# A change to a kernel

A Trainium2 kernel in raw Bass. Each change is traced through the code before it is run; then its result is given, and at the end why.

## The inputs

From the reference program:

~~~python
kernel_name = 'mk_cond_resid_d2_seqx_r8_a81c6f'
~~~

The reference program's inputs, by name, type and shape:

~~~text
x: float32 [128, 32, 128]
cond_8: float32 [128, 8]
L0_cond_skill_gate: float32 [8, 128, 512]
L0_cond_skill_up: float32 [8, 128, 512]
L0_cond_skill_down: float32 [8, 512, 128]
L0_cond_shared_gate: float32 [128, 512]
L0_cond_shared_up: float32 [128, 512]
L0_cond_shared_down: float32 [512, 128]
L1_cond_W_base: float32 [128, 128]
L1_cond_b_base: float32 [128]
L1_cond_As: float32 [8, 16, 128]
L1_cond_Bs: float32 [8, 128, 16]
~~~

## The kernel

This version passes the check below.

~~~python
from contextlib import ExitStack
import numpy as np
import concourse.bass as bass
from concourse import mybir
P = 128
B, S, H, I = 128, 32, 128, 512
E, K = 8, 2
R, LORA_SCALE = 16, 2.0
NUM_MOE_LAYERS = 12
T = 16
N = T * S
TILES = B // T
FIRST = 3
NB = I // P
GU = 2 * I
WC = GU + NB * H
NC = 3
CH = WC // NC
WARM = 10
MARK = 5
SETS = 4
PAIRS = 2
ROWS = {"s": T, "f": T, "h": T // 2, "q": T // 4}
STEPS = {"s": NB, "f": NB, "h": NB // 2, "q": NB // 4}
FULLS, HALVES, QUARTERS = 12, 7, 8
HALF_AT = FULLS * T
QUARTER_AT = HALF_AT + HALVES * T // 2
SLOTS = QUARTER_AT + QUARTERS * T // 4
QUANTA = SLOTS // (T // 4)
ROUTED = "h" "fq" "fh" "fq" "fhq" "fh" "fq" "fh" "fq" "fhq" "fh" "fq" "fq"
UNITS = len(ROUTED)
KINDS = "s" * FIRST + ROUTED + "s" * (TILES - FIRST)
ALL = len(KINDS)
LATE = FIRST + UNITS
BEGIN = [sum(STEPS[k] for k in KINDS[:v]) for v in range(ALL + 1)]
FLOW = [(v, j) for v in range(ALL) for j in range(STEPS[KINDS[v]])]
EARLY = BEGIN[FIRST]
def nth(v):
    return KINDS[:v].count(KINDS[v])
def slot_of(v):
    return {"f": T * nth(v), "h": HALF_AT + T // 2 * nth(v), "q": QUARTER_AT + T // 4 * nth(v)}[KINDS[v]]
def tile_of(v):
    return nth(v)
def split_plan():
    due = []
    for v in range(FIRST, LATE):
        first = BEGIN[v]
        last = {"f": (first - 2, first, first + 1), "h": (first - 2, first - 1, first),
                "q": (first - 2, first - 2, first - 1)}[KINDS[v]]
        due += [(last[c], v, c) for c in range(NC)]
    plan = {}
    room = [1.0] * len(FLOW)
    for last, v, c in sorted(due, reverse=True):
        by_pool = KINDS[v] == "q" and c == NC - 1
        at = last
        while not by_pool and room[at] < 1.0:
            at -= 1
        if not by_pool:
            room[at] -= 1.0
        plan.setdefault(at, []).append((v, c))
    return {at: sorted(chunks) for at, chunks in plan.items()}
SPLITS = split_plan()
FINISH = {BEGIN[v + 1] + (1 if v >= LATE - 2 else 2): v for v in range(ALL - 1)}
C_TRI, C_ONE, C_STEP, C_TRI8, C_CEIL, C_TILE, C_OWN, C_B, C_IOTA, C_ID, C_END = np.cumsum(
    [0, P, P, 7 * E, E * E, E // 2, UNITS, 2 * UNITS, 1, SLOTS, P]).tolist()
C_EARLY = C_IOTA + E
def constants():
    c = np.zeros((P, C_END), np.float32)
    i = np.arange(P)
    c[:, C_TRI:C_ONE] = i[:, None] < i[None, :]
    c[:, C_ID:C_END] = np.eye(P)
    c[:, C_ONE:C_STEP] = 1.0
    c[:, C_IOTA:C_ID] = np.arange(SLOTS)
    c[:, C_B] = i
    full, half, quarter = T * np.arange(E) + 12, T // 2 * np.arange(2 * E) + 4, T // 4 * np.arange(4 * E)
    c[:, C_STEP:C_TRI8] = np.concatenate([full, half, quarter])
    e = np.arange(E)
    c[:, C_TRI8:C_CEIL] = (e[None, :] < e[:, None]).reshape(1, -1)
    c[:, C_CEIL:C_TILE] = 2 * np.arange(E // 2)
    slot = np.array([slot_of(v) for v in range(FIRST, LATE)])
    kind = np.array(list(ROUTED))
    c[:, C_TILE:C_OWN] = slot / T
    at_half = np.where(kind == "f", np.where(slot == HALF_AT - T, slot // 8 + 1, QUANTA), slot // 8)
    c[:, C_OWN:C_B:2] = QUANTA // 2 - 1 - at_half
    c[:, C_OWN + 1:C_B:2] = np.where(kind == "q", QUANTA - 1 - slot // 4, -1)
    return c
def moe_lora_kernel(nc, xT, cond, condT, skill_w, shared_w, lora_w, bias, const, outT):
    f32, f32r = mybir.dt.float32, mybir.dt.float32r
    i32, u32 = mybir.dt.int32, mybir.dt.uint32
    ALU, ACT, AX = mybir.AluOpType, mybir.ActivationFunctionType, mybir.AxisListType
    ENG = mybir.EngineType
    ds = bass.ds
    with ExitStack() as ctx:
        def sb(name, shape, dt=f32):
            return ctx.enter_context(nc.sbuf_tensor(name, shape, dt))
        def raw_and_low(name):
            at = nc.sbuf_base
            low = sb(f"{name}_lo", [P, WC], f32r)
            return nc.alloc_sbuf_tensor_at(f"{name}_raw", [P, WC], f32, offset=at), low
        def bank(name):
            return ctx.enter_context(nc.psum_tensor(name, [P, N], f32))
        def sem(name):
            return ctx.enter_context(nc.semaphore(name))
        acc = sb("acc", [P, B * S])
        x_hl = sb("x_hl", [P, 2, B * S], f32r)
        y = sb("y", [P, SLOTS * S])
        w_hi = [sb(f"w_hi{i}", [P, WC], f32r) for i in range(SETS)]
        w_raw, w_lo = zip(*(raw_and_low(f"w{i}") for i in range(SETS)))
        sh_hi = sb("sh_hi", [P, WC], f32r)
        sh_raw, sh_lo = raw_and_low("sh")
        xg = {k: [sb(f"xg_{k}{i}", [P, 2, ROWS[k] * S], f32r) for i in range(2)] for k in "fhq"}
        g = [sb(f"g{i}", [P, N]) for i in range(NB)]
        a_hi = [sb(f"a_hi{j}", [P, N], f32r) for j in range(NB)]
        a_lo = [sb(f"a_lo{j}", [P, N], f32r) for j in range(NB)]
        lora_raw = sb("lora_raw", [P, 3 * P])
        lora_hi = sb("lora_hi", [P, 3 * P], f32r)
        lora_lo = sb("lora_lo", [P, 3 * P], f32r)
        bias_sb = sb("bias_sb", [P, 1])
        cond_er = sb("cond_er", [P, B])
        pair = [sb(f"pair{i}", [P, N]) for i in range(PAIRS)]
        z_hi, z_lo = [w_hi[i][:, 0:N] for i in range(2)], [w_lo[i][:, 0:N] for i in range(2)]
        h_hi, h_lo = w_hi[2][:, 0:N], w_lo[2][:, 0:N]
        h_last = y[:, 0:N]
        M, O, A = 7 * E * E, 3 * E * E, 2 * E * UNITS
        more = y[:, 0:M].rearrange("p (e t) -> p e t", e=E)
        before = y[:, M:M + O].rearrange("p (k e f) -> p k e f", k=3, e=E)
        own = y[0:1, M + O:M + O + A].rearrange("p (u k e) -> p u k e", k=2, e=E)
        past = y[0:1, M + O + A:M + O + A + UNITS * (3 * E - 1)].rearrange("p (u e) -> p u e", u=UNITS)
        const_sb = sb("const_sb", [P, C_END])
        logits = sb("logits", [P, E])
        negmax = sb("negmax", [P, 2])
        expd = sb("expd", [P, E])
        expsum = sb("expsum", [P, 2])
        gelu_unused = sb("gelu_unused", [P, 1])
        probs = sb("probs", [P, E])
        top = sb("top", [P, 8])
        top_i = sb("top_i", [P, 8], u32)
        top_f = sb("top_f", [P, K])
        hot = sb("hot", [P, K, E])
        chosen = sb("chosen", [P, E])
        topsum = sb("topsum", [P, 2])
        wn = sb("wn", [P, 3, K])
        w_rep = sb("w_rep", [P, 2, K, P], f32r)
        b_rep = sb("b_rep", [P, P], f32r)
        pos_rep = sb("pos_rep", [P, K, P], f32r)
        ident = sb("ident", [P, P], f32r)
        whole = sb("whole", [P, 3, E])
        quanta = sb("quanta", [P, E])
        pairs = sb("pairs", [P, E // 2])
        odd_pairs = sb("odd_pairs", [P, 1])
        past_full = sb("past_full", [P, E])
        less_half = sb("less_half", [P, E])
        to_half = sb("to_half", [P, E])
        to_quarter = sb("to_quarter", [P, E])
        moved_quarter = sb("moved_quarter", [P, E])
        moved = sb("moved", [P, E])
        at_full = sb("at_full", [P, E])
        place_k = sb("place_k", [P, K, E])
        pos = sb("pos", [P, K])
        expert_f = sb("expert_f", [1, UNITS])
        at_slot = sb("at_slot", [P, K, SLOTS], f32r)
        w_slot = sb("w_slot", [P, SLOTS])
        expert_i = sb("expert_i", [1, 32], i32)
        slot_i = sb("slot_i", [1, SLOTS], i32)
        pos_i = sb("pos_i", [1, B, K], i32)
        G = [bank("G0"), bank("G1")]
        U = [bank("U0"), bank("U1")]
        D = [bank("D0"), bank("D1")]
        HB, OB = bank("HB"), bank("OB")
        POS = SLOTS
        def small(k, n=1):
            return D[0][:, k * E:(k + n) * E]
        both, starts, odd_total = small(0), small(1, 3).rearrange("p (k e) -> p k e", k=3), small(4)[:, 0:1]
        rest, after_half, moved_half, place = small(5), small(6), small(7), small(8)
        half_shift, quarter_shift, numbers = small(9), small(10), small(11)
        owner = small(12, 2).rearrange("p (k e) -> p k e", k=2)
        tri = small(E + 8, E).rearrange("p (e f) -> p e f", f=E)
        cond_in, const_in, const_rest_in = sem("cond_in"), sem("const_in"), sem("const_rest_in")
        x0_in, shared_in = sem("x0_in"), [sem(f"shared{k}_in") for k in range(NC)]
        x_in = [sem(f"x{t}_in") for t in range(1, TILES)]
        lora_in, bias_in, cond_er_in = sem("lora_in"), sem("bias_in"), sem("cond_er_in")
        raw_in = [sem(f"raw{i}_in") for i in range(SETS)]
        warm_ready, negmax_ready, exp_done = sem("warm_ready"), sem("negmax_ready"), sem("exp_done")
        chosen_ready, counts_done, pos_ready = sem("chosen_ready"), sem("counts_done"), sem("pos_ready")
        weights_ready, w_rep_done, rep_ready = sem("weights_ready"), sem("w_rep_done"), sem("rep_ready")
        expert_ready, slots_ready = sem("expert_ready"), sem("slots_ready")
        tables_done, tables_ready = sem("tables_done"), sem("tables_ready")
        sh_hi_done, sh_lo_done = sem("sh_hi_done"), [sem(f"sh_lo{k}_done") for k in range(NC)]
        x_hi_done, x0_lo_done, x_lo_done = sem("x_hi_done"), sem("x0_lo_done"), sem("x_lo_done")
        lora_ready, lora_hi_done, lora_split = sem("lora_ready"), sem("lora_hi_done"), sem("lora_split")
        whi_done = [sem(f"whi{c}_done") for c in range(NC)]
        wlo_done = [sem(f"wlo{c}_done") for c in range(NC)]
        quarter_wlo_done = sem("quarter_wlo_done")
        gathered = {k: sem(f"gathered_{k}") for k in "fhq"}
        gate_done, up_done, down_done = sem("gate_done"), sem("up_done"), sem("down_done")
        gelu_done, mul_done = sem("gelu_done"), sem("mul_done")
        ahi_done, alo_done = sem("ahi_done"), sem("alo_done")
        y_done = sem("y_done")
        pair_done, pairs_added = sem("pair_done"), sem("pairs_added")
        zhi_done, zlo_done = sem("zhi_done"), sem("zlo_done")
        h_done, hw_done = sem("h_done"), sem("hw_done")
        hhi_done, hlo_done = sem("hhi_done"), sem("hlo_done")
        o_done, out_ready, stored = sem("o_done"), sem("out_ready"), sem("stored")
        dve_step = sem("dve_step")
        block = ctx.enter_context(nc.Block())
        def cols(t, n=N):
            return slice(t * n, (t + 1) * n)
        def chunk(k):
            return slice(k * CH, (k + 1) * CH)
        def w_set(v):
            return (v - FIRST) % SETS
        def weights(v):
            return (sh_hi, sh_lo) if KINDS[v] == "s" else (w_hi[w_set(v)], w_lo[w_set(v)])
        def before_quarters(v):
            return v - FIRST - KINDS[:v].count("q")
        @block.sync
        def _(sp):
            sp.dma_start(logits[:], cond).then_inc(cond_in, 16)
            def load_shared(k):
                sp.dma_start(sh_raw[:, chunk(k)], shared_w[:, chunk(k)]).then_inc(shared_in[k], 16)
            sp.dma_start(acc[:, 0:N], xT[:, 0:N]).then_inc(x0_in, 16)
            sp.dma_start(const_sb[:, 0:C_EARLY], const[:, 0:C_EARLY]).then_inc(const_in, 16)
            load_shared(1)
            load_shared(2)
            for t in range(1, TILES):
                sp.dma_start(acc[:, cols(t)], xT[:, cols(t)]).then_inc(x_in[t - 1], 16)
            sp.dma_start(const_sb[:, C_EARLY:], const[:, C_EARLY:]).then_inc(const_rest_in, 16)
            def fetch(v):
                if v - SETS >= FIRST:
                    sp.wait_ge(down_done, v - SETS + 1)
                e = sp.value_load(expert_i[0:1, v - FIRST:v - FIRST + 1], min_val=0, max_val=E - 1)
                sp.dma_start(w_raw[w_set(v)][:], skill_w[ds(e, 1)].rearrange("e p c -> p (e c)")
                             ).then_inc(raw_in[w_set(v)], 16)
            sp.wait_ge(expert_ready, 1)
            for v in range(FIRST, FIRST + SETS):
                fetch(v)
            sp.dma_start(lora_raw[:], lora_w).then_inc(lora_in, 16)
            sp.dma_start(bias_sb[:], bias).then_inc(bias_in, 16)
            for r in range(R):
                sp.dma_start(cond_er[r:P:R, :], condT).then_inc(cond_er_in, 16)
            for v in range(FIRST + SETS, LATE):
                fetch(v)
            for t in range(TILES):
                sp.wait_ge(out_ready, t + 1)
                sp.dma_start(outT[:, cols(t)], acc[:, cols(t)]).then_inc(stored, 16)
            sp.wait_ge(stored, 16 * TILES)
        @block.tensor
        def _(pe):
            def product(out, lhs, rhs, start, stop):
                pe.matmul(out, lhs[0], rhs[0], start=start, stop=False)
                pe.matmul(out, lhs[0], rhs[1], start=False, stop=False)
                return pe.matmul(out, lhs[1], rhs[0], start=False, stop=stop)
            def first_product(w, rhs):
                pe.wait_ge(x_hi_done, 1)
                pe.wait_ge(sh_hi_done, 1)
                pe.matmul(G[0][:], w[0][:, 0:P], rhs[0], start=True, stop=False)
                pe.wait_ge(x0_lo_done, 1)
                pe.matmul(G[0][:], w[0][:, 0:P], rhs[1], start=False, stop=False)
                pe.wait_ge(sh_lo_done[0], 1)
                return pe.matmul(G[0][:], w[1][:, 0:P], rhs[0], start=False, stop=True)
            def gate_and_up(q):
                v, j = FLOW[q]
                kind, w = KINDS[v], weights(v)
                blocks, n = NB // STEPS[kind], ROWS[kind] * S
                if kind == "s":
                    rhs = tuple(x_hl[:, k, cols(tile_of(v))] for k in range(2))
                    if j == 0 and 0 < v < FIRST:
                        pe.wait_ge(x_hi_done, v + 1)
                        pe.wait_ge(x_lo_done, v)
                    if v == 0 and j == 2:
                        pe.wait_ge(sh_lo_done[1], 1)
                else:
                    x = xg[kind][nth(v) % 2]
                    rhs = (x[:, 0, :], x[:, 1, :])
                    if j == 0:
                        pe.wait_ge(gathered[kind], nth(v) + 1)
                        pe.wait_ge(wlo_done[0], v - FIRST + 1)
                    if blocks * (j + 1) > NB // 2:
                        pe.wait_ge(wlo_done[1], v - FIRST + 1)
                if q >= 2:
                    pe.wait_ge(gelu_done, q - 1)
                if q == 0:
                    last = first_product(w, rhs)
                else:
                    for i in range(blocks):
                        c = 2 * (blocks * j + i) * P
                        last = product(G[q % 2][:, i * n:(i + 1) * n], (w[0][:, c:c + P], w[1][:, c:c + P]),
                                       rhs, True, True)
                last.then_inc(gate_done, 1)
                if q == 0:
                    count_products()
                if q >= 2:
                    pe.wait_ge(alo_done if q < EARLY + 2 else mul_done, q - 1)
                for i in range(blocks):
                    c = 2 * (blocks * j + i) * P + P
                    last = product(U[q % 2][:, i * n:(i + 1) * n], (w[0][:, c:c + P], w[1][:, c:c + P]),
                                   rhs, True, True)
                last.then_inc(up_done, 1)
            def down(q):
                v, j = FLOW[q]
                kind, w = KINDS[v], weights(v)
                blocks, n = NB // STEPS[kind], ROWS[kind] * S
                if j == 0:
                    if v >= 2:
                        pe.wait_ge(y_done, v - 1)
                    if v == 0:
                        pe.wait_ge(sh_lo_done[2], 1)
                    if v == 1:
                        pe.wait_ge(slots_ready, 1)
                    if kind == "q":
                        pe.wait_ge(quarter_wlo_done, nth(v) + 1)
                    elif kind != "s":
                        pe.wait_ge(wlo_done[2], before_quarters(v) + 1)
                pe.wait_ge(alo_done, q + 1)
                for i in range(blocks):
                    b = blocks * j + i
                    c = slice(GU + b * H, GU + (b + 1) * H)
                    last = product(D[(v + 1) % 2][:, 0:n], (w[0][:, c], w[1][:, c]),
                                   (a_hi[q % NB][:, i * n:(i + 1) * n], a_lo[q % NB][:, i * n:(i + 1) * n]),
                                   start=b == 0, stop=b == NB - 1)
                if j == STEPS[kind] - 1:
                    last.then_inc(down_done, 1)
            lora = [(lora_hi[:, k * P:(k + 1) * P], lora_lo[:, k * P:(k + 1) * P]) for k in range(3)]
            def lora_in_products(t):
                pe.wait_ge(zlo_done, t + 1)
                if t > 0:
                    pe.wait_ge(hlo_done, t)
                z = (z_hi[t % 2], z_lo[t % 2])
                product(HB[:], lora[0], z, True, True).then_inc(h_done, 1)
                if t > 0:
                    pe.wait_ge(out_ready, t)
                product(OB[:], lora[1], z, True, False)
            def lora_out_product(t):
                pe.wait_ge(hlo_done, t + 1)
                product(OB[:], lora[2], (h_hi, h_lo), False, True).then_inc(o_done, 1)
            def count_products():
                pe.wait_ge(const_in, 16)
                pe.wait_ge(chosen_ready, 1)
                pe.matmul(HB[:, 0:E], const_sb[:, C_TRI:C_ONE], chosen[:], start=True, stop=True)
                pe.matmul(HB[:, E:2 * E], const_sb[:, C_ONE:C_STEP], chosen[:], start=True, stop=True
                          ).then_inc(counts_done, 1)
            def table_products():
                pe.wait_ge(slots_ready, 1)
                pe.wait_ge(rep_ready, 1)
                for k in range(K):
                    for part in range(2):
                        pe.matmul(OB[:, 0:SLOTS], w_rep[:, part, k, :], at_slot[:, k, :],
                                  start=k + part == 0, stop=k + part == K)
                for k in range(K):
                    pe.matmul(HB[:, 0:SLOTS], b_rep[:], at_slot[:, k, :], start=k == 0, stop=k == K - 1)
                for k in range(K):
                    last = pe.matmul((HB, OB)[k][:, POS:POS + B], pos_rep[:, k, :], ident[:],
                                     start=True, stop=True)
                last.then_inc(tables_done, 1)
            pe.wait_ge(warm_ready, 1)
            for _ in range(WARM):
                pe.matmul(OB[:, 0:P], g[3][:, 0:P], g[3][:, 0:P], start=True, stop=True)
            for q in range(BEGIN[LATE + 1] + 2):
                gate_and_up(q)
                if q >= 2:
                    down(q - 2)
                if q == BEGIN[1] + 2:
                    table_products()
            pe.wait_ge(lora_split, 1)
            for q in range(BEGIN[LATE + 1] + 2, len(FLOW), 2):
                t = (q - BEGIN[LATE + 1]) // 2 - 1
                gate_and_up(q)
                down(q - 2)
                if t < 6:
                    lora_in_products(t)
                gate_and_up(q + 1)
                down(q - 1)
                if t < 6:
                    lora_out_product(t)
            down(len(FLOW) - 2)
            down(len(FLOW) - 1)
            lora_in_products(6)
            last = acc[:, cols(7)]
            pe.wait_ge(y_done, ALL)
            pe.matmul(G[0][:], lora_raw[:, 0:P], last, start=True, stop=True).then_inc(h_done, 1)
            pe.matmul(U[0][:], lora_raw[:, P:2 * P], last, start=True, stop=False)
            lora_out_product(6)
            pe.wait_ge(hw_done, 8)
            pe.matmul(U[0][:], lora_raw[:, 2 * P:3 * P], h_last, start=False, stop=True).then_inc(o_done, 1)
        @block.scalar
        def _(act):
            act.dma_start(sh_raw[:, chunk(0)], shared_w[:, chunk(0)]).then_inc(shared_in[0], 16)
            act.wait_ge(negmax_ready, 1)
            act.activation(expd[:], logits[:], ACT.Exp, bias=negmax[:, 1:2], scale=1.0,
                           accum_out=expsum[:, 0:1]).then_inc(exp_done, 1)
            def split_x(t):
                act.wait_ge(x0_in if t == 0 else x_in[t - 1], 16)
                act.activation(x_hl[:, 0, cols(t)], acc[:, cols(t)], ACT.Copy).then_inc(x_hi_done, 1)
            split_x(0)
            for k in range(NC):
                act.wait_ge(shared_in[k], 16)
                act.activation(sh_hi[:, chunk(k)], sh_raw[:, chunk(k)], ACT.Copy).then_inc(sh_hi_done, 1)
                if k == 0:
                    act.activation(gelu_unused[:], negmax[:, 1:2], ACT.Gelu_apprx_tanh)
            def split_weights(v, k):
                if k == 0:
                    act.wait_ge(raw_in[w_set(v)], 16 * ((v - FIRST) // SETS) + 16)
                i = w_set(v)
                act.activation(w_hi[i][:, chunk(k)], w_raw[i][:, chunk(k)], ACT.Copy
                               ).then_inc(whi_done[k], 1)
            def gelu(q):
                act.wait_ge(gate_done, q + 1)
                if q >= NB:
                    act.wait_ge(alo_done, q - NB + 1)
                act.activation(g[q % NB][:], G[q % 2][:], ACT.Gelu_apprx_tanh).then_inc(gelu_done, 1)
            def high_part(q):
                act.wait_ge(mul_done, q + 1)
                act.activation(a_hi[q % NB][:], U[q % 2][:] if q < EARLY else g[q % NB][:], ACT.Copy
                               ).then_inc(ahi_done, 1)
            def tables():
                act.wait_ge(tables_done, 1)
                act.activation(slot_i[:], HB[0:1, 0:SLOTS], ACT.Copy, scale=float(S))
                act.activation(pos_i[:, :, 0], HB[0:1, POS:POS + B], ACT.Copy, scale=float(S))
                act.activation(pos_i[:, :, 1], OB[0:1, POS:POS + B], ACT.Copy, scale=float(S)
                               ).then_inc(tables_ready, 1)
            def split_lora():
                act.wait_ge(lora_ready, 1)
                act.activation(lora_hi[:], lora_raw[:], ACT.Copy).then_inc(lora_hi_done, 1)
            def split_z(t):
                act.wait_ge(pairs_added, t + 1)
                if t >= FIRST:
                    act.wait_ge(y_done, t + UNITS + 1)
                if t > 1:
                    act.wait_ge(h_done, t - 1)
                    act.wait_ge(o_done, t - 1)
                act.activation(z_hi[t % 2], acc[:, cols(t)], ACT.Copy).then_inc(zhi_done, 1)
            def split_h(t):
                act.wait_ge(hw_done, t + 1)
                if t > 0:
                    act.wait_ge(o_done, t)
                act.activation(h_hi, HB[:], ACT.Copy).then_inc(hhi_done, 1)
            def output(t, o_bank):
                act.wait_ge(o_done, t + 1)
                act.activation(acc[:, cols(t)], o_bank[:], ACT.Identity, bias=bias_sb[:, 0:1], scale=1.0
                               ).then_inc(out_ready, 1)
            for q in range(EARLY):
                gelu(q)
                for t in (2 * q + 1, 2 * q + 2):
                    if t < TILES:
                        split_x(t)
                if q == BEGIN[1] + 3:
                    tables()
                for v, k in SPLITS.get(q, ()):
                    split_weights(v, k)
                high_part(q)
            for q in range(EARLY, BEGIN[LATE + 1]):
                gelu(q)
                if q > EARLY:
                    high_part(q - 1)
                for v, k in SPLITS.get(q, ()):
                    split_weights(v, k)
                if q == BEGIN[LATE]:
                    split_lora()
            act.wait_ge(bias_in, 16)
            for q in range(BEGIN[LATE + 1], len(FLOW), 2):
                t = (q - BEGIN[LATE + 1]) // 2 - 1
                gelu(q)
                high_part(q - 1)
                if 0 <= t < 6:
                    split_h(t)
                if t == 6:
                    split_z(6)
                gelu(q + 1)
                high_part(q)
                if t < 5:
                    split_z(t + 1)
                if 0 <= t < 6:
                    output(t, OB)
            high_part(len(FLOW) - 1)
            split_h(6)
            output(6, OB)
            output(7, U[0])
        @block.vector
        def _(dve):
            count = [0]
            def step(instruction):
                count[0] += 1
                instruction.then_inc(dve_step, 1)
                return count[0]
            def seen(n):
                dve.wait_ge(dve_step, n)
            dve.memset(g[3][:], 1.0).then_inc(warm_ready, 1)
            dve.wait_ge(cond_in, 16)
            seen(step(dve.reduce_max(negmax[:, 0:1], logits[:], AX.X)))
            dve.tensor_scalar(negmax[:, 1:2], negmax[:, 0:1], -1.0, None, ALU.mult).then_inc(negmax_ready, 1)
            dve.wait_ge(exp_done, 1)
            seen(step(dve.reciprocal(expsum[:, 1:2], expsum[:, 0:1])))
            seen(step(dve.tensor_scalar(probs[:], expd[:], expsum[:, 1:2], None, ALU.mult)))
            seen(step(dve.max(top[:], probs[:])))
            found = step(dve.max_index(top_i[:], top[:], probs[:]))
            summed = step(dve.tensor_tensor(topsum[:, 0:1], top[:, 0:1], top[:, 1:2], ALU.add))
            seen(found)
            index = step(dve.tensor_copy(top_f[:], top_i[:, 0:K]))
            seen(summed)
            inverted = step(dve.reciprocal(topsum[:, 1:2], topsum[:, 0:1]))
            dve.wait_ge(x_hi_done, 1)
            dve.tensor_tensor(x_hl[:, 1, 0:N], acc[:, 0:N], x_hl[:, 0, 0:N].bitcast(f32), ALU.subtract
                              ).then_inc(x0_lo_done, 1)
            dve.wait_ge(sh_hi_done, 1)
            dve.tensor_tensor(sh_lo[:, chunk(0)], sh_raw[:, chunk(0)], sh_hi[:, chunk(0)].bitcast(f32),
                              ALU.subtract).then_inc(sh_lo_done[0], 1)
            dve.wait_ge(const_in, 16)
            seen(index)
            marked = step(dve.tensor_tensor(
                hot[:], const_sb[:, C_IOTA:C_IOTA + E].unsqueeze(1).to_broadcast([P, K, E]),
                top_f[:].unsqueeze(2).to_broadcast([P, K, E]), ALU.is_equal))
            seen(inverted)
            normal = step(dve.tensor_scalar(wn[:, 0, :], top[:, 0:K], topsum[:, 1:2], None, ALU.mult))
            seen(marked)
            dve.tensor_tensor(chosen[:], hot[:, 0, :], hot[:, 1, :], ALU.add).then_inc(chosen_ready, 1)
            seen(normal)
            scale = 1.0 / NUM_MOE_LAYERS
            partly = step(dve.tensor_scalar(wn[:, 1, :], wn[:, 0, :], 1.0 - scale, None, ALU.mult))
            seen(partly)
            dve.scalar_tensor_tensor(wn[:, 2, :], wn[:, 0, :], scale, wn[:, 1, :], ALU.mult, ALU.add
                                     ).then_inc(weights_ready, 1)
            rank, length = HB[:, 0:E], HB[:, E:2 * E]
            full, half, odd = whole[:, 0], whole[:, 1], whole[:, 2]
            start, half_at, odd_at = starts[:, 0], starts[:, 1], starts[:, 2]
            def count_units():
                step(dve.tensor_copy(tri, const_sb[:, C_TRI8:C_CEIL].rearrange("p (e f) -> p e f", f=E)))
                step(dve.tensor_scalar(numbers, const_sb[:, C_IOTA:C_IOTA + E], float(1 - E), None, ALU.add))
                dve.wait_ge(counts_done, 1)
                seen(step(dve.tensor_tensor(
                    more, length.unsqueeze(2).to_broadcast([P, E, 7 * E]),
                    const_sb[:, C_STEP:C_TRI8].unsqueeze(1).to_broadcast([P, E, 7 * E]), ALU.is_gt)))
                step(dve.reduce_sum(full, more[:, :, 0:E], AX.X))
                halved = step(dve.reduce_sum(both, more[:, :, E:3 * E], AX.X))
                counted = step(dve.reduce_sum(quanta[:], more[:, :, 3 * E:7 * E], AX.X))
                seen(halved)
                step(dve.scalar_tensor_tensor(half, full, -2.0, both, ALU.mult, ALU.add))
                step(dve.scalar_tensor_tensor(rest, full, -float(T), rank, ALU.mult, ALU.add))
                seen(counted)
                step(dve.scalar_tensor_tensor(odd, both, -2.0, quanta[:], ALU.mult, ALU.add))
            def order_units():
                seen(count[0])
                step(dve.reduce_sum(odd_total, odd, AX.X))
                seen(step(dve.tensor_tensor(
                    before, tri.unsqueeze(1).to_broadcast([P, 3, E, E]),
                    whole[:].unsqueeze(2).to_broadcast([P, 3, E, E]), ALU.mult)))
                step(dve.reduce_sum(starts, before, AX.X))
                seen(step(dve.tensor_tensor(
                    pairs[:], const_sb[:, C_CEIL:C_TILE], odd_total.to_broadcast([P, E // 2]), ALU.is_lt)))
                seen(step(dve.reduce_sum(odd_pairs[:], pairs[:], AX.X)))
                step(dve.tensor_scalar(half_at, half_at, odd_pairs[:], None, ALU.add))
            def compare_units():
                seen(count[0])
                step(dve.tensor_tensor(
                    own, const_sb[0:1, C_OWN:C_B].rearrange("p (u k) -> p u k", k=2).unsqueeze(3)
                    .to_broadcast([1, UNITS, 2, E]),
                    starts[0:1, 1:3].unsqueeze(1).to_broadcast([1, UNITS, 2, E]), ALU.is_equal))
                step(dve.tensor_tensor(
                    owner[0:1], numbers[0:1].unsqueeze(1).to_broadcast([1, 2, E]), whole[0:1, 1:3], ALU.mult))
                step(dve.tensor_tensor(
                    past[:, :, 0:E - 1], const_sb[0:1, C_TILE:C_OWN].unsqueeze(2).to_broadcast([1, UNITS, E - 1]),
                    start[0:1, 1:E].unsqueeze(1).to_broadcast([1, UNITS, E - 1]), ALU.is_ge))
            def name_experts():
                seen(count[0])
                seen(step(dve.tensor_tensor(
                    past[:, :, E - 1:].rearrange("p u (k e) -> p u k e", k=2), own,
                    owner[0:1].unsqueeze(1).to_broadcast([1, UNITS, 2, E]), ALU.mult)))
                seen(step(dve.reduce_sum(expert_f[:], past, AX.X)))
                dve.tensor_copy(expert_i[:, 0:UNITS], expert_f[:]).then_inc(expert_ready, 1)
            def place_rows():
                seen(count[0])
                fulls = step(dve.tensor_tensor(past_full[:], start, full, ALU.add))
                less = step(dve.tensor_tensor(less_half[:], half_at, half, ALU.subtract))
                step(dve.scalar_tensor_tensor(after_half, half, -float(T // 2), rest, ALU.mult, ALU.add))
                seen(fulls)
                shifted = step(dve.scalar_tensor_tensor(half_shift, past_full[:], 2.0, half_at, ALU.mult, ALU.add))
                seen(less)
                turned = step(dve.scalar_tensor_tensor(quarter_shift, less_half[:], 2.0, odd_at, ALU.mult, ALU.subtract))
                seen(shifted)
                step(dve.tensor_scalar(to_half[:], half_shift, -float(T // 2), float(SLOTS - T // 2),
                                       ALU.mult, ALU.add))
                seen(turned)
                seen(step(dve.tensor_scalar(to_quarter[:], quarter_shift, float(T // 4), float(T // 4),
                                            ALU.mult, ALU.add)))
                step(dve.scalar_tensor_tensor(moved_half, rest, 0.0, to_half[:], ALU.is_ge, ALU.mult))
                seen(step(dve.scalar_tensor_tensor(moved_quarter[:], after_half, 0.0, to_quarter[:],
                                                   ALU.is_ge, ALU.mult)))
                seen(step(dve.tensor_tensor(moved[:], moved_half, moved_quarter[:], ALU.add)))
                seen(step(dve.scalar_tensor_tensor(at_full[:], start, float(T), moved[:], ALU.mult, ALU.add)))
                seen(step(dve.tensor_tensor(place, rank, at_full[:], ALU.add)))
                seen(step(dve.tensor_tensor(
                    place_k[:], hot[:], place.unsqueeze(1).to_broadcast([P, K, E]), ALU.mult)))
                dve.reduce_sum(pos[:], place_k[:], AX.X).then_inc(pos_ready, 1)
            def split_weights(v, k):
                dve.wait_ge(whi_done[k], v - FIRST + 1)
                i = w_set(v)
                dve.tensor_tensor(w_lo[i][:, chunk(k)], w_raw[i][:, chunk(k)],
                                  w_hi[i][:, chunk(k)].bitcast(f32), ALU.subtract).then_inc(wlo_done[k], 1)
            def multiply(q):
                dve.wait_ge(gelu_done, q + 1)
                dve.wait_ge(up_done, q + 1)
                dve.tensor_tensor(U[q % 2][:] if q < EARLY else g[q % NB][:], g[q % NB][:], U[q % 2][:], ALU.mult
                                  ).then_inc(mul_done, 1)
            def low_part(q):
                dve.wait_ge(ahi_done, q + 1)
                dve.tensor_tensor(a_lo[q % NB][:], U[q % 2][:] if q < EARLY else g[q % NB][:],
                                  a_hi[q % NB][:].bitcast(f32), ALU.subtract).then_inc(alo_done, 1)
            def finish(v, added=0):
                dve.wait_ge(down_done, v + 1)
                bank = D[(v + 1) % 2]
                if KINDS[v] == "s":
                    t = cols(tile_of(v))
                    if added:
                        dve.wait_ge(pairs_added, added)
                    dve.tensor_tensor(acc[:, t], bank[:], acc[:, t], ALU.add).then_inc(y_done, 1)
                else:
                    m, slot = ROWS[KINDS[v]], slot_of(v)
                    dve.tensor_tensor(y[:, slot * S:(slot + m) * S].rearrange("p (b s) -> p b s", s=S),
                                      bank[:, 0:m * S].rearrange("p (b s) -> p b s", s=S),
                                      w_slot[:, slot:slot + m].unsqueeze(2).to_broadcast([P, m, S]),
                                      ALU.mult).then_inc(y_done, 1)
            def add_pairs(t, finished=0):
                dve.wait_ge(pair_done, t + 1)
                if finished:
                    dve.wait_ge(y_done, finished)
                dve.tensor_tensor(acc[:, cols(t)], acc[:, cols(t)], pair[t % PAIRS][:], ALU.add
                                  ).then_inc(pairs_added, 1)
            def split_z(t):
                dve.wait_ge(zhi_done, t + 1)
                dve.tensor_tensor(z_lo[t % 2], acc[:, cols(t)], z_hi[t % 2].bitcast(f32), ALU.subtract
                                  ).then_inc(zlo_done, 1)
            def weigh_h(t, h_bank, out):
                dve.wait_ge(h_done, t + 1)
                dve.tensor_tensor(out.rearrange("p (b s) -> p b s", s=S),
                                  h_bank[:].rearrange("p (b s) -> p b s", s=S),
                                  cond_er[:, t * T:(t + 1) * T].unsqueeze(2).to_broadcast([P, T, S]),
                                  ALU.mult).then_inc(hw_done, 1)
            def split_h(t):
                dve.wait_ge(hhi_done, t + 1)
                dve.tensor_tensor(h_lo, HB[:], h_hi.bitcast(f32), ALU.subtract).then_inc(hlo_done, 1)
            def base_product():
                dve.wait_ge(lora_in, 16)
                dve.tensor_tensor(lora_raw[:, P:2 * P], lora_raw[:, P:2 * P], const_sb[:, C_ID:C_END], ALU.add
                                  ).then_inc(lora_ready, 1)
                dve.wait_ge(cond_er_in, 16 * R)
                return step(dve.tensor_scalar(cond_er[:], cond_er[:], LORA_SCALE, None, ALU.mult))
            def split_lora():
                dve.wait_ge(lora_hi_done, 1)
                dve.tensor_tensor(lora_lo[:], lora_raw[:], lora_hi[:].bitcast(f32), ALU.subtract
                                  ).then_inc(lora_split, 1)
            count_units()
            for q in range(EARLY):
                multiply(q)
                if q == 0:
                    order_units()
                elif q == 1:
                    compare_units()
                elif q == 2:
                    name_experts()
                elif q == 3:
                    place_rows()
                for v, k in SPLITS.get(q, ()):
                    split_weights(v, k)
                if q == BEGIN[2] + 1:
                    dve.wait_ge(tables_done, 1)
                    weighed = step(dve.tensor_copy(w_slot[:], OB[:, 0:SLOTS]))
                if q in FINISH:
                    finish(FINISH[q])
                low_part(q)
            seen(weighed)
            for q in range(EARLY, BEGIN[LATE + 1]):
                multiply(q)
                if q > EARLY:
                    low_part(q - 1)
                for v, k in SPLITS.get(q, ()):
                    if not (KINDS[v] == "q" and k == NC - 1):
                        split_weights(v, k)
                if q in FINISH:
                    finish(FINISH[q])
                if q == BEGIN[LATE] - 1:
                    scaled = base_product()
                if q == BEGIN[LATE] + 2:
                    split_lora()
            seen(scaled)
            for q in range(BEGIN[LATE + 1], len(FLOW), 2):
                t = (q - BEGIN[LATE + 1]) // 2 - 1
                multiply(q)
                low_part(q - 1)
                if t == 6:
                    split_z(6)
                elif t >= 0:
                    weigh_h(t, HB, HB[:])
                if t < 7:
                    add_pairs(t + 1, t + 1 + UNITS + 1 if FIRST <= t + 1 < 6 else 0)
                if 0 <= t < 6:
                    split_h(t)
                multiply(q + 1)
                low_part(q)
                if q + 1 in FINISH:
                    finish(FINISH[q + 1], 7 if FINISH[q + 1] == ALL - 2 else 0)
                if t < 5:
                    split_z(t + 1)
            low_part(len(FLOW) - 1)
            finish(ALL - 1, 8)
            weigh_h(6, HB, HB[:])
            split_h(6)
            weigh_h(7, G[0], h_last)
        @block.gpsimd
        def _(pool):
            pool.wait_ge(const_in, 16)
            pool.tensor_copy(b_rep[:], const_sb[:, C_B:C_B + 1].to_broadcast([P, P]))
            def split_shared(k):
                pool.wait_ge(sh_hi_done, k + 1)
                pool.tensor_tensor(sh_lo[:, chunk(k)], sh_raw[:, chunk(k)],
                                   sh_hi[:, chunk(k)].bitcast(f32), ALU.subtract).then_inc(sh_lo_done[k], 1)
            def split_x(t):
                pool.wait_ge(x_hi_done, t + 1)
                pool.tensor_tensor(x_hl[:, 1, cols(t)], acc[:, cols(t)], x_hl[:, 0, cols(t)].bitcast(f32),
                                   ALU.subtract).then_inc(x_lo_done, 1)
            def mark_slots():
                pool.wait_ge(const_rest_in, 16)
                pool.tensor_copy(ident[:], const_sb[:, C_ID:C_END])
                pool.wait_ge(pos_ready, 1)
                for k in range(K):
                    pool.tensor_scalar(at_slot[:, k, :], const_sb[:, C_IOTA:C_ID], pos[:, k:k + 1], None, ALU.is_equal)
                pool.tensor_copy(pos_rep[:], pos[:].unsqueeze(2).to_broadcast([P, K, P])).then_inc(slots_ready, 1)
            split_shared(1)
            split_shared(2)
            pool.wait_ge(weights_ready, 1)
            w_all = wn[:, 2, :].unsqueeze(2).to_broadcast([P, K, P])
            pool.tensor_copy(w_rep[:, 0], w_all).then_inc(w_rep_done, 1)
            pool.wait_ge(w_rep_done, 1)
            pool.tensor_tensor(w_rep[:, 1], w_all, w_rep[:, 0].bitcast(f32), ALU.subtract).then_inc(rep_ready, 1)
            for t in range(1, MARK):
                split_x(t)
            mark_slots()
            for t in range(MARK, TILES):
                split_x(t)
            pool.wait_ge(tables_ready, 1)
            pool.wait_ge(x0_lo_done, 1)
            pool.wait_ge(x_lo_done, TILES - 1)
            def gather(v):
                kind = KINDS[v]
                if nth(v) >= 2:
                    used = [u for u in range(v) if KINDS[u] == kind][-2]
                    pool.wait_ge(up_done, BEGIN[used + 1])
                _, row = nc.values_load_multi_w_load_instructions(
                    slot_i[0:1, slot_of(v):slot_of(v) + ROWS[kind]], engines=[ENG.Pool],
                    min_val=0, max_val=(B - 1) * S,
                    skip_runtime_bounds_check_because="the slots hold 32 times a batch row's number")
                x = xg[kind][nth(v) % 2]
                for i in range(ROWS[kind]):
                    last = pool.tensor_copy(x[:, :, i * S:(i + 1) * S], x_hl[:, :, ds(row[i], S)])
                last.then_inc(gathered[kind], 1)
            def split_down(v):
                i, c = w_set(v), chunk(NC - 1)
                pool.wait_ge(whi_done[NC - 1], v - FIRST + 1)
                pool.tensor_tensor(w_lo[i][:, c], w_raw[i][:, c], w_hi[i][:, c].bitcast(f32),
                                   ALU.subtract).then_inc(quarter_wlo_done, 1)
            gather(FIRST)
            for v in range(FIRST + 1, LATE):
                gather(v)
                if KINDS[v - 1] == "q":
                    split_down(v - 1)
            split_down(LATE - 1)
            def add_rows(t):
                flat = pos_i[:].rearrange("p b k -> p (b k)")
                for h in range(2):
                    _, at = nc.values_load_multi_w_load_instructions(
                        flat[0:1, ds(t * K * T + h * T, T)], engines=[ENG.Pool],
                        min_val=0, max_val=(SLOTS - 1) * S,
                        skip_runtime_bounds_check_because="the positions are 32 times a slot's number")
                    if h == 0 and t == 0:
                        pool.wait_ge(y_done, FIRST + UNITS)
                    if h == 0 and t >= PAIRS:
                        pool.wait_ge(pairs_added, t - PAIRS + 1)
                    for i in range(T // 2):
                        c = (h * T // 2 + i) * S
                        last = pool.tensor_tensor(pair[t % PAIRS][:, c:c + S], y[:, ds(at[2 * i], S)],
                                                  y[:, ds(at[2 * i + 1], S)], ALU.add)
                last.then_inc(pair_done, 1)
            for t in range(TILES):
                add_rows(t)
_OUT = "out_dram"
def kernel(**inputs):
    import concourse.bacc as bacc
    from concourse.bass_utils import run_bass_kernel_spmd
    x = np.asarray(inputs["x"])
    cond = np.asarray(inputs["cond_8"])
    def packed(gate, up, down):
        lead = gate.shape[:-2]
        gate = gate.reshape(*lead, H, NB, 1, P)
        up = up.reshape(*lead, H, NB, 1, P)
        both = np.concatenate([gate, up], axis=-2).reshape(*lead, H, GU)
        down = np.moveaxis(down.reshape(*lead, NB, P, H), -3, -2).reshape(*lead, P, NB * H)
        return np.ascontiguousarray(np.concatenate([both, down], axis=-1))
    a = {n: np.asarray(v) for n, v in inputs.items()}
    arrays = {
        "xT": np.ascontiguousarray(x.reshape(B * S, H).T),
        "cond": np.ascontiguousarray(cond),
        "condT": np.ascontiguousarray(cond.T),
        "skill_w": packed(a["L0_cond_skill_gate"], a["L0_cond_skill_up"], a["L0_cond_skill_down"]),
        "shared_w": packed(a["L0_cond_shared_gate"], a["L0_cond_shared_up"], a["L0_cond_shared_down"]),
        "lora_w": np.ascontiguousarray(np.concatenate([
            a["L1_cond_As"].reshape(E * R, H).T,
            a["L1_cond_W_base"].T,
            a["L1_cond_Bs"].transpose(0, 2, 1).reshape(E * R, H)], axis=1)),
        "bias": np.ascontiguousarray(a["L1_cond_b_base"].reshape(H, 1)),
        "const": constants(),
    }
    nc = bacc.Bacc("TRN2", target_bir_lowering=False, num_devices=1)
    aps = {n: nc.dram_tensor(n, v.shape, mybir.dt.from_np(v.dtype), kind="ExternalInput").ap()
           for n, v in arrays.items()}
    outT = nc.dram_tensor(_OUT, (H, B * S), mybir.dt.float32, kind="ExternalOutput").ap()
    moe_lora_kernel(nc, **aps, outT=outT)
    result = run_bass_kernel_spmd(nc, [arrays], core_ids=[0]).results[0][_OUT]
    return np.ascontiguousarray(np.asarray(result).T).reshape(B, S, H)
~~~

## The check

Each version is built for the chip and then run in the instruction-level simulator with its race detector on. The run must end, and the outputs must be finite and agree with the reference within bounds. A version can fail by a data race, a semaphore race, a deadlock, NaN or inf, wrong values, a read of memory that it has not written, or a refusal by the build. The simulator fills memory that was never written with NaN and refuses most reads of bytes that still belong to an earlier tile. The race detector takes semaphore waits and drains, with what follows from them, as order. Queue order serves between TensorE's matmuls and transposes, except in the row-tile case below; on another engine it does not order a compute instruction's write after an earlier compute instruction's read, whatever the distance. It also counts as data races, when nothing orders them, two engines on one PSUM bank and 32-partition quadrant, reads included; two matmuls from different row tiles of one tiling mode into one bank and quadrant; and two Pool instructions in which different Q7 cores both read or both write the same 16 partitions, the cores being counted from each operand's start partition. A wait on an engine's compute instruction covers its earlier compute instructions. Most reads of SBUF or PSUM bytes last written under another tensor's name are refused, padding included.

## Change 1, to the kernel above

~~~diff
--- before.py
+++ after.py
@@ -49,14 +49,12 @@
                 "q": (first - 2, first - 2, first - 1)}[KINDS[v]]
         due += [(last[c], v, c) for c in range(NC)]
     plan = {}
-    room = [1.0] * len(FLOW)
+    room = [2.0 if KINDS[v] == "f" and j == NB - 1 else 1.0 for v, j in FLOW]
     for last, v, c in sorted(due, reverse=True):
-        by_pool = KINDS[v] == "q" and c == NC - 1
         at = last
-        while not by_pool and room[at] < 1.0:
+        while room[at] < 1.0:
             at -= 1
-        if not by_pool:
-            room[at] -= 1.0
+        room[at] -= 1.0
         plan.setdefault(at, []).append((v, c))
     return {at: sorted(chunks) for at, chunks in plan.items()}
 SPLITS = split_plan()
@@ -190,7 +188,6 @@
         lora_ready, lora_hi_done, lora_split = sem("lora_ready"), sem("lora_hi_done"), sem("lora_split")
         whi_done = [sem(f"whi{c}_done") for c in range(NC)]
         wlo_done = [sem(f"wlo{c}_done") for c in range(NC)]
-        quarter_wlo_done = sem("quarter_wlo_done")
         gathered = {k: sem(f"gathered_{k}") for k in "fhq"}
         gate_done, up_done, down_done = sem("gate_done"), sem("up_done"), sem("down_done")
         gelu_done, mul_done = sem("gelu_done"), sem("mul_done")
@@ -211,8 +208,6 @@
             return (v - FIRST) % SETS
         def weights(v):
             return (sh_hi, sh_lo) if KINDS[v] == "s" else (w_hi[w_set(v)], w_lo[w_set(v)])
-        def before_quarters(v):
-            return v - FIRST - KINDS[:v].count("q")
         @block.sync
         def _(sp):
             sp.dma_start(logits[:], cond).then_inc(cond_in, 16)
@@ -307,10 +302,8 @@
                         pe.wait_ge(sh_lo_done[2], 1)
                     if v == 1:
                         pe.wait_ge(slots_ready, 1)
-                    if kind == "q":
-                        pe.wait_ge(quarter_wlo_done, nth(v) + 1)
-                    elif kind != "s":
-                        pe.wait_ge(wlo_done[2], before_quarters(v) + 1)
+                    if kind != "s":
+                        pe.wait_ge(wlo_done[2], v - FIRST + 1)
                 pe.wait_ge(alo_done, q + 1)
                 for i in range(blocks):
                     b = blocks * j + i
@@ -672,8 +665,7 @@
                 if q > EARLY:
                     low_part(q - 1)
                 for v, k in SPLITS.get(q, ()):
-                    if not (KINDS[v] == "q" and k == NC - 1):
-                        split_weights(v, k)
+                    split_weights(v, k)
                 if q in FINISH:
                     finish(FINISH[q])
                 if q == BEGIN[LATE] - 1:
@@ -751,17 +743,8 @@
                 for i in range(ROWS[kind]):
                     last = pool.tensor_copy(x[:, :, i * S:(i + 1) * S], x_hl[:, :, ds(row[i], S)])
                 last.then_inc(gathered[kind], 1)
-            def split_down(v):
-                i, c = w_set(v), chunk(NC - 1)
-                pool.wait_ge(whi_done[NC - 1], v - FIRST + 1)
-                pool.tensor_tensor(w_lo[i][:, c], w_raw[i][:, c], w_hi[i][:, c].bitcast(f32),
-                                   ALU.subtract).then_inc(quarter_wlo_done, 1)
-            gather(FIRST)
-            for v in range(FIRST + 1, LATE):
+            for v in range(FIRST, LATE):
                 gather(v)
-                if KINDS[v - 1] == "q":
-                    split_down(v - 1)
-            split_down(LATE - 1)
             def add_rows(t):
                 flat = pos_i[:].rearrange("p b k -> p (b k)")
                 for h in range(2):
~~~

### Trace

**Step 1. The hunks in order.**
- `split_plan`: `room` becomes 2.0 at the last step of each "f" unit. The pool exemption goes, so every (unit, chunk) takes a room.
- The semaphore `quarter_wlo_done` and the helper `before_quarters` are removed.
- PE `down`: every routed unit waits `wlo_done[2]` at `v - FIRST + 1`.
- Vector loop: the quarter filter goes, so Vector writes chunk 2 of `w_lo` for "q" units too.
- Pool: `split_down` and its three call sites go; the loop is `for v in range(FIRST, LATE): gather(v)`.

**Step 2. Unit starts.** ROUTED spells h f q f h f q f h q f h f q f h f q f h q f h f q f q, 27 units. BEGIN for v=3..30 is 12, 14, 18, 19, 23, 25, 29, 30, 34, 36, 37, 41, 43, 47, 48, 52, 54, 58, 59, 63, 65, 66, 70, 72, 76, 77, 81, 82. LATE is 30 and BEGIN[31]=86. Double rooms are q = 17, 22, 28, 33, 40, 46, 51, 57, 62, 69, 75, 80.

**Step 3. The plan by hand.** Could `at` run below zero, or a chunk leave the loops? From the end:
- v=29 has limits 79, 79, 80. Chunk 2 takes 80, chunk 1 takes 79, chunk 0 takes 78.
- v=28 has 75, 77, 78: chunk 2 to 77, chunk 1 to 76, chunk 0 to 75.
- v=27 has 74, 74, 75: chunk 2 to 75 (its second room), chunk 1 to 74, chunk 0 to 73.

Continuing to the front, for v=3..29:
- chunk 0: 9, 12, 15, 17, 20, 22, 25, 28, 30, 33, 35, 39, 41, 44, 46, 49, 51, 54, 57, 59, 62, 64, 68, 70, 73, 75, 78
- chunk 1: 10, 13, 16, 18, 21, 23, 26, 28, 31, 33, 37, 40, 42, 45, 47, 50, 52, 55, 57, 60, 62, 66, 69, 71, 74, 76, 79
- chunk 2: 11, 14, 17, 19, 22, 24, 27, 29, 32, 34, 38, 40, 43, 46, 48, 51, 53, 56, 58, 61, 63, 67, 69, 72, 75, 77, 80

The lowest is 9 and the highest is 80. The first loop covers 0..11 and the second 12..85, so all 81 chunks are issued.

**Step 4. Do counts name the right unit?** `wlo_done[k]` and `whi_done[k]` are single counters, so each chunk's column must be in unit order. All three lists strictly rise. Where one q holds two units (17 holds v=5 chunk 2 and v=6 chunk 0), `sorted(chunks)` puts the lower unit first. For each unit, chunk 0 comes before 1 and 2, so the `raw_in` wait under `if k == 0` stands in front of all three ACT reads. Vector is now the only engine incrementing `wlo_done[2]`, once per unit; v=5 gives count 3, v=29 gives 27, which is what PE waits for.

**Step 5. Can PE wait for a split that Vector issues too late?** Vector's splits at `at` follow `multiply(at)`, which needs `up_done` at+1, so a chunk needed before gate g must have at ≤ g-1.
- Chunk 0 is needed at the first gate: v=3 at 9 for 12, v=5 at 15 for 18, v=29 at 78 for 81.
- Chunk 1 is needed when `blocks * (j + 1) > NB // 2`: "f" at first+2, "h" at first+1, "q" at first. v=4: 13 for 16. v=7: 21 for 24. v=29: 79 for 81.
- Chunk 2 is needed by `down(first)`, issued after `gate_and_up(first+2)`, so at must be ≤ first+2. v=5: 17 against 20. v=16: 46 against 49. v=29: 80 against 83.

The limits in `due` keep every other unit inside these, because the search only moves downwards.

**Step 6. Can moving earlier make ACT wait for a fetch that needs later work?** Chunk 0 of v waits `raw_in`; `fetch(v)` waits `down_done` v-3, the end of unit v-4. That down is issued in PE trip BEGIN[v-3]+1 and needs `low_part(BEGIN[v-3]-1)`. Before splits at `at`, ACT has issued `high_part(at-1)` and Vector `low_part(at-1)`, so at ≥ BEGIN[v-3] is needed.
- v=7: 20 against 14. v=8: 22 against 18. v=12: 33 against 29. v=16: 44 against 37. v=20: 54 against 48. v=23: 62 against 58. v=29: 78 against 72.

The others have margins of four or more too. That PE trip also needs `finish(v-6)` for `y_done`, placed at BEGIN[v-5]+2. Two neighbouring units span at least three steps, so this is an earlier Vector trip. Inside Pool's gather loop, PE's gathered operand depends only on Pool's earlier `up_done` waits. No cycle.

**Step 7. ACT against Vector inside one trip.** In the second loop, ACT does `gelu(q)`, `high_part(q-1)`, splits; Vector does `multiply(q)`, `low_part(q-1)`, splits, `finish`. `whi_done` for the trip needs ACT work ahead of it and, for chunk 0, the `raw_in` wait, and `high_part(q-1)` needs a `mul_done` from Vector's preceding trip. Two splits in one trip (such as 17, 28 and 75) change no dependency. At q=75 Vector waits `whi_done[2]` for v=27, and ACT issues that before v=28 chunk 0 or after it? Sorting puts (27,2) first on both engines, so they agree.

**Step 8. Reuse of the bytes.** Vector's new instruction reads `w_raw` and `w_hi` chunk 2 and writes `w_lo` over `w_raw`. Who could overwrite these unordered? The next DMA into the set waits `down_done`; that unit's down waited `wlo_done[2]`, hence the Vector split finished. ACT's next write of `w_hi` comes after the `raw_in` wait on that DMA. PE's read of `w_lo` follows the exact `v - FIRST + 1` wait. The operands are SBUF on both inputs at partition 0, the same form as Vector's other splits, and all written: `w_raw` by DMA and `w_hi` by ACT, under the names read.

**Step 9. Late aliases.** `z_hi`, `z_lo`, `h_hi` and `h_lo` use columns 0:512, chunk 0, of sets 0..2. Their first ACT write is in the trip starting at q=86, after `gelu(87)` waited `gate_done` 88; the last routed gate and up were at q=81. Chunk 2 is untouched by them.

**Step 10. Did Pool lose an order it needed?** `split_down` brought a wait on `whi_done[2]`. Gathers write `xg`; for nth ≥ 2 they wait `up_done` at BEGIN[used+1], and the second-last unit of that kind shares the `nth % 2` buffer. v=9 has nth=1 and needs none; v=12 has used=5 and waits `up_done` 19, covering q=18. Their reads of `x_hl` and `slot_i` were ordered before the loop by `tables_ready`, `x0_lo_done` and `x_lo_done`. `add_rows` has its own `y_done` wait of 30. Nothing leaned on the removed wait.

**Step 11. PSUM and the early table reads.** ACT reads OB in `tables()` at q=7; Vector copies OB at q=9, after `multiply(9)` waited `gelu_done` 10, which covers ACT's earlier read. The only first-loop splits are v=3's at 9, 10 and 11, and they touch no PSUM. No name of the removed helpers or semaphore is left in the printed code.

**Step 12. Weighing.** No fault was found. The riskiest new access is Vector's chunk 2 split of a quarter unit, whose result PE reads in `down`; `pe.wait_ge(wlo_done[2], v - FIRST + 1)` closes it, given the rising order of Step 4. The forecast is that the version passes; the remaining doubt is an error in the hand plan.

Verdict before the run: it passes the check (chance of passing: 94 in 100).

### Result

The version passed the check. It also gave the right result on a Trainium2 chip.

## Why change 1 passed

A near version deadlocked:

~~~text
DeadlockException: Deadlock detected!
simulate(): machine quiescent with 34 timeline(s) still parked — deadlock:
  core 0 I-2376: parked on SemWait { wait: SyncWait { sync_type: semaphore, id: 117, ant_name: Some("raw0_in"), wait_mode: sem_ge_imm, wait_value: Some(16), wait_reg: None }, receive_overhead_ns: 8 }
  core 0 I-3130: parked on SemWait { wait: SyncWait { sync_type: semaphore, id: 144, ant_name: Some("whi0_done"), wait_mode: sem_ge_imm, wait_value: Some(1), wait_reg: None }, receive_overhead_ns: 7 }
[cut]
~~~

From that version to this one:

~~~diff
--- before.py
+++ after.py
@@ -50,5 +50,5 @@
         due += [(last[c], v, c) for c in range(NC)]
     plan = {}
-    room = [1.0] * len(FLOW)
+    room = [2.0 if KINDS[v] == "f" and j == NB - 1 else 1.0 for v, j in FLOW]
     for last, v, c in sorted(due, reverse=True):
         at = last
~~~

`split_plan` now gives every chunk a room: 27 units times `NC` make 81 chunks, none later than step 80. With `room = [1.0] * len(FLOW)` each needs its own step, so they fill 0 to 80 and v=3 chunk 0 lands on 0. In trip 0 ACT then waits for `raw_in[0]` at 16 and Vector for `whi_done[0]` at 1: the two parked waits printed, `raw0_in` and `whi0_done`.

The rest of the cycle comes from the code. That DMA is issued by `fetch(3)` after `sp.wait_ge(expert_ready, 1)`. `expert_ready` is raised in `name_experts()`, which Vector reaches only under `elif q == 2`, behind its parked wait. The printed part names neither SP nor `expert_ready`.

The changed line, `2.0 if KINDS[v] == "f" and j == NB - 1 else 1.0`, opens twelve more places, and eleven are used. The v=3 chunks then fall on 9, 10 and 11, well behind `name_experts()`. The rule is the code's own: the engines issue their streams in order, and a split may not precede the work that names its expert. In the kernel before the change, `by_pool` kept the eight quarter chunks out of the rooms.

The trace in hindsight. One count in Step 1 is false: `split_down` had two call sites, `split_down(v - 1)` and `split_down(LATE - 1)`, not three. Nothing later rests on it. Step 3 decided it: its plan recounts exactly, 81 chunks from 9 to 80. Steps 4 to 8 close counter order, deadlines and byte reuse. Step 6 is incomplete: it tests fetches from v=7 on, whose wait is `down_done`, and leaves out v=3 to 6, which depend on `expert_ready` from `name_experts()` in Vector's trip 2. That is where the near version stopped. Step 3 asks only whether `at` runs below zero or a chunk leaves the loops, and a plan starting at 0 would pass both tests. The 9 of Step 3 against the `q == 2` of the code does close the omitted case. The result settles the doubt left in Step 12 about the hand plan.

To carry over. When a backward scheduler receives more items with the same capacity, compute the earliest trip it reaches and check that the work feeding those first items, here `name_experts()`, is issued ahead of it on every engine that waits.
